# A change to a kernel

A Trainium2 kernel in raw Bass. Each change is traced through the code before it is run; then its result is given, and at the end why.

## The inputs

The reference program's inputs, by name, type and shape:

~~~text
x: float32 [64, 64, 1024]
itok_B_78_3631: int32 [64]
itok_B_0_7: int32 [64]
itok_B_2182_4065: int32 [64]
_lenS: int32 [64]
L0_cond_log_dt: float32 [64]
L0_cond_C: float32 [64, 64, 2]
L0_cond_log_A_real: float32 [64, 64]
L0_cond_A_imag: float32 [64, 64]
L0_cond_D: float32 [64]
L1_cond_W_sess: float32 [8, 64, 128]
L1_cond_b_sess: float32 [8, 128]
L1_cond_W2: float32 [128, 64]
L1_cond_b2: float32 [64]
~~~

## The kernel

This version passes the check below. Parts that the changes do not touch are left out, as marked.

~~~python
import math
from contextlib import ExitStack
import concourse.bass as bass
from concourse import mybir
F32 = mybir.dt.float32
F32R = mybir.dt.float32r
I32 = mybir.dt.int32
F16 = mybir.dt.float16
ALU = mybir.AluOpType
ACT = mybir.ActivationFunctionType
B, C, T = 64, 64, 1024
N = 64
HID, SESS = 128, 8
P = 128
HALF = T // 2
CH = T // P
DUOS = CH // 2
SPLIT = CH - 3
RAD = 32
KPAD = T + P
QUAD = 4
ROUNDS = C // QUAD
AHEAD = 2
HELD = 4
GROUP = 8
BODIES = C // GROUP
PAIRS = C // 2
PG = GROUP // 2
STEPS = 2 * PAIRS
LEAD = 3
EARLY = C - 16
XRING = 6
DIRECT = C - 4
ZRING = 4
MAGIC = 1.5 * 2.0 ** 23
TURN = 6.283185
INV_TURN = 1.0 / (2.0 * math.pi)
LN2_HI = 0.693359375
LN2_LO = math.log(2.0) - LN2_HI
def need(eng, sem, value):
    if isinstance(value, int) and value <= 0:
        return
    eng.wait_ge(sem, value)
def build_program(nc, x, len1, sid, len2, chans, log_dt, cc, log_a, a_imag, dskip, w_sess, b_sess, w2, b2, out):
    kr = nc.dram_tensor("kr", (C, KPAD), F32, kind="Internal").ap()
    xcd = nc.dram_tensor("xcd", (B, C, T), F32, kind="Internal").ap()
# ... lines 47 to 49 left out
    def chunk_rows(rows, q, h, g):
        view = bass.AP(rows.tensor, 0, [[2 * T, PAIRS], [T, 2], [P, 2], [C * T, B], [2 * P, DUOS], [1, P]])
        return view[bass.ds(q, 1), h, g ^ h].rearrange("q b m t -> (q b) m t")
    ctx = ExitStack()
    with ctx:
        def sb(name, shape, dt=F32):
            return ctx.enter_context(nc.sbuf_tensor(name, shape, dt))
        def sem(name):
            return ctx.enter_context(nc.semaphore(name))
        ident = sb("ident", [P, P])
        row_t = sb("row_t", [P, T], F16)
        len1_i = sb("len1_i", [P, 1], I32)
        limit = sb("limit", [P, 2])
# ... lines 63 to 84 left out
        small = sb("small", [C, 18, N])
        stack = sb("stack", [C, 4, P])
# ... lines 87 to 105 left out
        wl = sb("wl", [P, 4, T], F32R)
        xh = sb("xh", [P, 2, 2, CH * B], F32R)
        xl = sb("xl", [P, 2, 2, CH * B], F32R)
        xf = sb("xf", [P, 2, 2, CH * B])
        xc = sb("xc", [P, PG, T])
        hid = wf[:, 4:8].rearrange("p k (b t) -> p k b t", b=2)
        tmask = sb("tmask", [P, 2, HALF], F16)
        z = sb("z", [P, ZRING, T])
        def xf_of(q):
            return xc[:, q - 2, :].rearrange("p (h t) -> p h t", h=2) if 2 <= q < HELD else xf[:, q % 2]
        wb = sb("wb", [P, PAIRS, HID])
        ws = sb("ws", [P, SESS, HID])
        row_i = xc[:, PG - 1, :].bitcast(I32)
        ps_t = ctx.enter_context(nc.psum_tensor("ps_t", [P, 2, 512], F32))
        ps_y = ctx.enter_context(nc.psum_tensor("ps_y", [P, 4, 512], F32))
        ps_k = ctx.enter_context(nc.psum_tensor("ps_k", [P, 2, 512], F32))
        ps_o = ps_t
        ps_row = ps_k
        ps_first = [ps_t[:], ps_y[:, 0:2, :], ps_y[:, 2:4, :], ps_t[:]]
        ps_h = ps_y[:].rearrange("p (s b) t -> p s b t", b=2)
        in_ld = sem("in_ld")
        in_la = sem("in_la")
        in_ai = sem("in_ai")
        in_len1 = sem("in_len1")
        in_ints = sem("in_ints")
        in_sids = sem("in_sids")
        in_late = sem("in_late")
        in_d = sem("in_d")
        ident_done = sem("ident_done")
        iota_done = sem("iota_done")
        exps_done = sem("exps_done")
        d_zero = sem("d_zero")
        chain = sem("chain")
        abs_done = sem("abs_done")
        red_half = sem("red_half")
        sin_half = sem("sin_half")
        coef_done = sem("coef_done")
        stack_done = sem("stack_done")
        par_t = sem("par_t")
        par_done = sem("par_done")
        mag_arg = sem("mag_arg")
        mag_done = sem("mag_done")
        half_done = sem("half_done")
        maker = sem("maker")
        wave_arg = sem("wave_arg")
        wave_done = sem("wave_done")
        sum_done = sem("sum_done")
        e_done = sem("e_done")
        k_done = sem("k_done")
        krow_done = sem("krow_done")
        k_pad = sem("k_pad")
        k_stored = sem("k_stored")
        onehot_done = sem("onehot_done")
        bias_mm = sem("bias_mm")
        limit_done = sem("limit_done")
        tables_done = sem("tables_done")
        x_loaded = [sem(f"x_loaded{n}") for n in range(XRING)]
        w_loaded = [sem(f"w_loaded{n}") for n in range(PG)]
        w_first = [sem(f"w_first{n}") for n in range(4)]
        early_rows = sem("early_rows")
        late_rows = sem("late_rows")
        xt_done = sem("xt_done")
        xf_done = sem("xf_done")
        xh_done = sem("xh_done")
        xl_done = sem("xl_done")
        wh_odd = sem("wh_odd")
# ... lines 172 to 180 left out
        xc_loaded = [sem(f"xc_loaded{n}") for n in range(PG)]
        in_ws = sem("in_ws")
        wb_masked = sem("wb_masked")
        row_done = sem("row_done")
# ... lines 185 to 193 left out
        def load_rows(queue, b, channels, done):
            queue.dma_start(xc[b * C + channels.start:b * C + channels.stop, 0:2, :], xc_pairs[b, channels, 0:2, :]
                            ).then_inc(done, 16)
        def store_part(queue, q, h, g):
            queue.dma_start(chunk_rows(xcd, q, h, g), xin[g * B:(g + 1) * B, q % XRING, h]
                            ).then_inc(y_stored[q % XRING], 16)
        def move_part(queue, c, g, n):
            h = c % 2
            to = xc[c:c + C + 1:C, n, :].rearrange("b (m v t) -> b m v t", v=2, t=P)[:, :, g ^ h, :]
            queue.dma_start(to, xin[g * B + 2 * n:g * B + 2 * n + 2, (c // 2) % XRING, h]
                            ).then_inc(direct_rows[n], 16)
        def finish_last(queue, g):
            for h in range(2):
                queue.wait_ge(y_done, C - 1 + h)
                move_part(queue, C - 2 + h, g, 0)
                if h == 0:
                    move_part(queue, C - 2 + h, g, 1)
                store_part(queue, PAIRS - 1, h, g)
                if h == 1:
                    move_part(queue, C - 2 + h, g, 1)
        def stores_of(n, pairs):
            return 64 * len(range(n, pairs, XRING))
        block = ctx.enter_context(nc.Block())
        def bodies_of(body):
            for i in range(BODIES):
                body(i)
        def blocks(w, n, odd):
            own = w[:, n, :].rearrange("p (m v t) -> p m v t", v=2, t=P)
            return own[:, :, 1, :] if odd else own[:, 1:, 0, :]
        def krows(j):
            return j if j <= AHEAD else AHEAD + (j - AHEAD) * QUAD
        def makes(i):
            return not isinstance(i, int) or i < BODIES - 1
        def pair_exists(i, k):
            return not isinstance(i, int) or PG * i + k < PAIRS
        def decays_left(i):
            return not isinstance(i, int) or i + 2 < BODIES
        MAKER = 5
        def angles(eng, own_engine, j):
            TT, TS = own_engine.tensor_tensor, own_engine.tensor_scalar
            own = par[:, 0, bass.ds(j * QUAD, QUAD)]
            need(eng, e_done, j * 1)
            TT(turns[:], own.unsqueeze(1).unsqueeze(3).to_broadcast([P, 2, QUAD, RAD]),
               exps[:].unsqueeze(2).to_broadcast([P, 2, QUAD, RAD]), ALU.mult).then_inc(maker, 1)
            eng.wait_ge(maker, j * MAKER + 1)
            TS(nearest[:, 0:2], turns[:], phase[:, 0:1], MAGIC, ALU.add, ALU.add).then_inc(maker, 1)
            TS(nearest[:, 2], turns[:, 1], phase[:, 1:2], MAGIC, ALU.add, ALU.add).then_inc(maker, 1)
        def decay_arguments(own_engine, own, done):
            own_engine.tensor_tensor(
                mag[:, :, own, :], par[:, 1, own].unsqueeze(1).unsqueeze(3).to_broadcast([P, 2, GROUP, RAD]),
                exps[:].unsqueeze(2).to_broadcast([P, 2, GROUP, RAD]), ALU.mult).then_inc(done, 1)
        @block.sync
        def _(sp):
            sp.dma_start(ld[:], log_dt.rearrange("(h a) -> h a", a=1)).then_inc(in_ld, 16)
            sp.dma_start(la[:], log_a).then_inc(in_la, 16)
            def load_w(i, k):
                if k % 2 == 0:
                    sp.wait_ge(k_stored, i * 32 + (16 * (k // 2) + 16))
                src = toeplitz[bass.ds(i * GROUP + 2 * k, 2)].rearrange("h s c -> s h c")
                sp.dma_start(wf[:, 2 * (k % PG):2 * (k % PG) + 2, :], src).then_inc(w_loaded[k % PG], 16)
            def store_kernels(j):
                sp.wait_ge(krow_done, krows(j + 1))
                sp.dma_start(kr[bass.ds(j * QUAD, QUAD), 0:T].rearrange("h (a b) -> h a b", b=RAD),
                             krow[:]).then_inc(k_stored, 16)
            def store_y(i, k):
                for h in range(2):
                    sp.wait_ge(y_done, i * GROUP + (2 * k + h + 1))
                    for g in range(2):
                        store_part(sp, i * PG + k, h, g)
            def load_first_x(k):
                for h in range(2):
                    for g in range(2):
                        sp.dma_start(xin[g * B:(g + 1) * B, k, h], chunk_rows(x, k, h, g)).then_inc(x_loaded[k], 16)
# ... lines 267 to 270 left out
                             bass.AP(dskip.tensor, q, [[C, 1], [QUAD, ROUNDS], [1, 1]]),
                             allow_slow_non_contiguous=True).then_inc(in_d, 16)
            sp.dma_start(kr[:, T:KPAD], zrow[:]).then_inc(k_pad, 16)
            sp.dma_start(len1_i[:], bass.AP(len1.tensor, 0, [[0, 2], [1, B], [1, 1]])).then_inc(in_len1, 16)
            load_first_x(1)
            load_first_x(3)
            sp.wait_ge(k_pad, 16)
            store_kernels(0)
            sp.wait_ge(k_stored, 16)
            for n in range(4):
                to, own = (w.rearrange("p (m v t) -> p m v t", v=2, t=P)[:, :, 1 - n % 2, :]
                           for w in (wf[:, n // 2, :], toeplitz[n // 2]))
                sp.dma_start(to, own).then_inc(w_first[n], 16)
            load_w(0, 1)
            store_kernels(1)
            load_w(0, 2)
            def load_tables():
                for n, v in enumerate((len2, chans, sid)):
                    sp.dma_start(ints[:, n, :], bass.AP(v.tensor, 0, [[0, P], [1, B]])).then_inc(in_ints, 16)
                sp.dma_start(sids[:], sid.rearrange("(a b) -> a b", a=1)).then_inc(in_sids, 16)
                sp.dma_start(bs[:], b_sess).then_inc(in_late, 16)
                sp.dma_start(w2_s[:], w2).then_inc(in_late, 16)
                for b in range(2):
                    sp.dma_start(ws[b * C:(b + 1) * C], w_sess.rearrange("s c n -> c s n")).then_inc(in_ws, 16)
                sp.dma_start(b2_col[:], bass.AP(b2.tensor, 0, [[0, 2], [1, C], [1, 1]])).then_inc(in_late, 16)
            def body1(i):
                for k in range(PG):
                    if pair_exists(i, k + 2) and not (isinstance(i, int) and i == 0 and k == 0):
                        load_w(i, k + 2)
                    if not (isinstance(i, int) and (i == 0 and k == 0 or i == BODIES - 1 and k == PG - 1)):
                        store_y(i - (k == 0), (k - 1) % PG)
                    if k % 2 == 1 and makes(i):
                        store_kernels(i * 2 + (k // 2 + AHEAD))
                    if i == 0 and k == 1:
                        load_tables()
                    if isinstance(i, int) and i == BODIES - 1 and k == 1:
                        sp.wait_ge(tables_done, 1)
                        for n in range(XRING):
                            sp.wait_ge(y_stored[n], stores_of(n, EARLY // 2))
                        load_rows(sp, 0, slice(0, EARLY), early_rows)
            bodies_of(body1)
            store_y(BODIES - 1, PG - 2)
            finish_last(sp, 0)
            for n in range(XRING):
                sp.wait_ge(y_stored[n], stores_of(n, PAIRS))
            def load_pair(q):
                need(sp, out_done, 2 * (q - PG) + 2)
                sp.dma_start(xc[:, q % PG, :], xc_rows[q * P:(q + 1) * P, :]).then_inc(xc_loaded[q % PG], 16)
            def store_pair(q):
                sp.wait_ge(out_done, 2 * q + 2)
                sp.dma_start(out_rows[q * P:(q + 1) * P, :], z[:, q % ZRING, :]).then_inc(stored[q % ZRING], 16)
# ... lines 322 to 333 left out
            for n in range(ZRING):
                sp.wait_ge(stored[n], 16 * (PAIRS // ZRING + (n == (PAIRS - 1) % ZRING)))
        @block.gpsimd
        def _(pool):
            nc.gpsimd.memset(dplace[:], 0.0)
            nc.gpsimd.memset(zrow[:], 0.0).then_inc(d_zero, 1)
            nc.gpsimd.memset(ones[:], 1.0).then_inc(ident_done, 1)
            pool.wait_ge(ident_done, 1)
            nc.gpsimd.affine_select(out=ident[:], in_=ones[:], compare_op=ALU.is_equal, fill=0.0, base=0,
                                    pattern=[[-1, P]], channel_multiplier=1).then_inc(ident_done, 1)
            nc.gpsimd.iota(exps_i[:, 0, :], pattern=[[-1, RAD]], base=RAD - 1, channel_multiplier=0).then_inc(iota_done, 1)
            nc.gpsimd.iota(exps_i[:, 1, :], pattern=[[-RAD, RAD]], base=RAD * (RAD - 1),
                           channel_multiplier=0).then_inc(iota_done, 1)
            pool.wait_ge(iota_done, 2)
            nc.gpsimd.tensor_copy(exps[:], exps_i[:]).then_inc(exps_done, 1)
            s = [small[:, n, :] for n in range(18)]
            c_re, c_im = ccs[:, :, 0], ccs[:, :, 1]
            pool.wait_ge(in_ai, 32)
            pool.wait_ge(abs_done, 1)
            for n, one, two in ((11, s[0], s[0]), (12, ai[:], ai[:]), (13, c_re, s[0]), (14, c_im, ai[:]),
                                (15, c_re, ai[:]), (16, c_im, s[0])):
                nc.gpsimd.tensor_tensor(s[n], one, two, ALU.mult).then_inc(coef_done, 1)
            pool.wait_ge(coef_done, 6)
            nc.gpsimd.tensor_tensor(s[11], s[11], s[12], ALU.add).then_inc(coef_done, 1)
            nc.gpsimd.tensor_tensor(s[14], s[14], s[13], ALU.subtract).then_inc(coef_done, 1)
            nc.gpsimd.tensor_tensor(s[15], s[15], s[16], ALU.add).then_inc(coef_done, 1)
            pool.wait_ge(exps_done, 1)
            pool.wait_ge(par_done, 1)
            pool.wait_ge(chain, 1)
            angles(pool, nc.gpsimd, 0)
            pool.wait_ge(half_done, 1)
            nc.gpsimd.tensor_tensor(s[3], s[17], s[12], ALU.mult).then_inc(coef_done, 1)
            nc.gpsimd.tensor_tensor(s[4], s[10], s[16], ALU.mult).then_inc(coef_done, 1)
            pool.wait_ge(coef_done, 11)
            nc.gpsimd.tensor_tensor(stack[:, 2, 0:N], s[3], s[4], ALU.subtract)
            nc.gpsimd.tensor_tensor(stack[:, 2, N:P], s[4], s[3], ALU.subtract).then_inc(stack_done, 1)
            pool.wait_ge(in_d, 64)
            pool.wait_ge(unit_done, 1)
            nc.gpsimd.tensor_scalar(dplace[:, :, RAD - 1], dplace[:, :, RAD - 1], unit[:], None, ALU.add
                                    ).then_inc(d_ready, 1)
            pool.wait_ge(e_done, 1)
            decay_arguments(nc.gpsimd, slice(GROUP, 2 * GROUP), mag_arg)
            nc.gpsimd.iota(duo_i[:], pattern=[[2 * P, DUOS], [1, P]], base=0, channel_multiplier=0).then_inc(iota_done, 1)
            nc.gpsimd.iota(row_i, pattern=[[1, T]], base=0, channel_multiplier=0).then_inc(iota_done, 1)
            for n in range(2):
                pool.wait_ge(iota_done, 4 + n)
                nc.gpsimd.iota(chan_i[n * C:(n + 1) * C, :], pattern=[[0, 1]], base=0,
                               channel_multiplier=1).then_inc(iota_done, 1)
            pool.wait_ge(iota_done, 6)
            nc.gpsimd.iota(sess_i[:], pattern=[[0, 1]], base=0, channel_multiplier=1).then_inc(iota_done, 1)
            def pick_weights(i, k):
                pair = bass.ds(i * PG + k, 1)
                for b in range(2):
                    own = slice(b * C, (b + 1) * C)
                    own_sid = pool.value_load(sids[0:1, bass.ds(i * GROUP + (2 * k + b), 1)], min_val=0, max_val=SESS - 1)
                    nc.gpsimd.tensor_tensor(wb[own, pair, :], ws[own, bass.ds(own_sid, 1), :],
                                            cols[own, pair, 2:3].to_broadcast([C, 1, HID]), ALU.mult
                                            ).then_inc(wb_masked, 1)
                    pool.wait_ge(wb_masked, i * GROUP + (2 * k + b + 1))
            def body1(i):
                for k in range(PG):
                    pool.wait_ge(y_done, i * GROUP + (2 * k + 1))
                    if k == 0 and decays_left(i):
                        decay_arguments(nc.gpsimd, bass.ds(i * GROUP + 2 * GROUP, GROUP), mag_arg)
                    if i == 1 and k == 0:
                        pool.wait_ge(tables_done, 1)
                        pool.wait_ge(in_sids, 16)
                        pool.wait_ge(in_ws, 32)
                    if i == BODIES - 1:
                        for n in range(2 * k, 2 * k + 2):
                            pick_weights(i - 1 + n // PG, n % PG)
                    elif i > 0:
                        pick_weights(i - 1, k)
            bodies_of(body1)
            for k in range(STEPS - 1):
                pool.wait_ge(z_done, k + 1)
                m, half = k // 2, slice((k % 2) * HALF, (k % 2 + 1) * HALF)
                nc.gpsimd.tensor_tensor(z[:, m % ZRING, half], z[:, m % ZRING, half], xc[:, m % PG, half], ALU.add
                                        ).then_inc(out_done, 1)
        @block.scalar
        def _(act):
            def load_x(i, k):
                slot = (i * PG + k) % XRING
                need(act, y_stored[slot], 64 * ((i * PG + k) // XRING))
                for h in range(2):
                    for g in range(2):
                        act.dma_start(xin[g * B:(g + 1) * B, slot, h], chunk_rows(x, i * PG + k, h, g)
                                     ).then_inc(x_loaded[slot], 16)
            act.dma_start(ai[:], a_imag).then_inc(in_ai, 16)
            act.dma_start(ccs[:], cc).then_inc(in_ai, 16)
            act.wait_ge(in_la, 16)
            nc.scalar.activation(small[:, 0, :], la[:], ACT.Exp).then_inc(abs_done, 1)
            load_x(0, 2)
            def waves(j):
                act.wait_ge(wave_arg, j * 2 + 1)
                nc.scalar.activation(wave[:, 0:2], wave[:, 0:2], ACT.Sin, scale=-TURN, bias=phase[:, 2:3]
                                     ).then_inc(wave_done, 1)
                act.wait_ge(wave_arg, j * 2 + 2)
                nc.scalar.activation(wave[:, 2], wave[:, 2], ACT.Sin, scale=-TURN, bias=phase[:, 3:4]
                                     ).then_inc(wave_done, 1)
            def decays(own, arg, count):
                act.wait_ge(arg, count)
                nc.scalar.activation(mag[:, :, own, :], mag[:, :, own, :], ACT.Exp).then_inc(mag_done, 1)
            def first_decays(j):
                for h in range(j * QUAD, (j + 1) * QUAD):
                    last = nc.scalar.activation(mag[:, :, h, :], exps[:], ACT.Exp, scale=par[:, 1, h:h + 1])
                last.then_inc(mag_done, 1)
            def copy_x(q):
                act.wait_ge(xt_done, q + 1)
                nc.scalar.copy(xf_of(q), ps_first[q] if q < HELD else ps_t[:]).then_inc(xf_done, 1)
            def split_x(i, k):
                q = i * PG + k
                if q >= HELD:
                    act.wait_ge(xt_done, q + 1)
                need(act, conv_done, 2 * q - 2)
                if q >= HELD:
                    copy_x(q)
                    nc.scalar.copy(xh[:, q % 2], ps_t[:]).then_inc(xh_done, 1)
                    return
                act.wait_ge(xf_done, q + 1)
                nc.scalar.copy(xh[:, q % 2], xf_of(q)).then_inc(xh_done, 1)
            act.wait_ge(exps_done, 1)
            act.wait_ge(par_done, 1)
            first_decays(0)
            act.wait_ge(red_half, 1)
            nc.scalar.activation(small[:, 5, :], stack[:, 1, 0:N], ACT.Tanh, scale=0.5).then_inc(sin_half, 1)
            nc.scalar.activation(small[:, 6:8, :], small[:, 3:5, :], ACT.Sin, scale=TURN).then_inc(sin_half, 1)
            copy_x(0)
            split_x(0, 0)
            waves(0)
            first_decays(1)
            decays(slice(GROUP, 2 * GROUP), mag_arg, 1)
            waves(1)
            copy_x(1)
            def split_w(i, k):
                need(act, w_loaded[(k // 2) % PG], i * 16 + (16 * (k // GROUP) + 16) - 16 * ((k // 2) % PG == 0))
                need(act, conv_done, i * GROUP + (k // 2 * 2 - 2))
                nc.scalar.copy(wh[:, k % 4, P:], wf[:, k % GROUP, P:]).then_inc(wh_done, 1)
            for n in range(2):
                act.wait_ge(w_first[2 * n], 16)
                nc.scalar.copy(blocks(wh, n, True), blocks(wf, n, True)).then_inc(wh_odd, 1)
                act.wait_ge(w_first[2 * n + 1], 16)
                nc.scalar.copy(blocks(wh, n, False), blocks(wf, n, False)).then_inc(wh_done, 1)
                if n == 0:
                    copy_x(2)
            split_x(0, 1)
            def body1(i):
                for k in range(PG):
                    if pair_exists(i, k + 2) and i + k // 2 > 0:
                        load_x(i, k + 2)
                    if pair_exists(i, k + 1):
                        if i + k > 0:
                            split_x(i, k + 1)
                        split_w(i, 2 * (k + 1))
                        if k % 2 == 0 and makes(i) and i + k > 0:
                            waves(i * 2 + (k // 2 + AHEAD))
                        split_w(i, 2 * (k + 1) + 1)
                        if i + k == 0:
                            waves(AHEAD)
                            copy_x(3)
                    if isinstance(i, int) and i == BODIES - 1 and k == 1:
                        act.wait_ge(tables_done, 1)
                        for n in range(XRING):
                            act.wait_ge(y_stored[n], stores_of(n, EARLY // 2))
                        load_rows(act, 1, slice(0, EARLY), early_rows)
                    if k == 2 and decays_left(i):
                        decays(bass.ds(i * GROUP + 2 * GROUP, GROUP), mag_arg, i + 2)
# ... lines 501 to 503 left out
            act.wait_ge(tables_done, 1)
            nc.scalar.copy(ps_row[:], row_t[:].rearrange("p (n t) -> p n t", n=2)).then_inc(row_done, 1)
            nc.scalar.activation(gelu_first[:], cols[:, 0, 0:1], ACT.Gelu)
            for c in range(DIRECT, C - 2):
# ... lines 508 to 523 left out
        def _(dve):
            steps = [0]
            def link(ins):
                steps[0] += 1
                ins.then_inc(chain, 1)
                dve.wait_ge(chain, steps[0])
# ... lines 530 to 537 left out
            link(last)
            s = [small[:, n, :] for n in range(18)]
            c_re, c_im = ccs[:, :, 0], ccs[:, :, 1]
            TT, TS, STT = nc.vector.tensor_tensor, nc.vector.tensor_scalar, nc.vector.scalar_tensor_tensor
            def reduce(j):
                dve.wait_ge(maker, j * MAKER + 2)
                STT(wave[:, 0:2], nearest[:, 0:2], MAGIC, turns[:], ALU.subtract, ALU.subtract).then_inc(wave_arg, 1)
                dve.wait_ge(maker, j * MAKER + 3)
                STT(wave[:, 2], nearest[:, 2], MAGIC, turns[:, 1], ALU.subtract, ALU.subtract).then_inc(wave_arg, 1)
            dve.wait_ge(ident_done, 2)
            nc.vector.tensor_reduce(unit[:], ident[:, RAD - 1::RAD], mybir.AxisListType.X, ALU.add).then_inc(unit_done, 1)
            whole, rem, poly = tiny[:, 0:1], tiny[:, 1:2], tiny[:, 2:3]
            dve.wait_ge(in_ld, 16)
            link(TS(whole, ld[:], 1.0 / math.log(2.0), MAGIC, ALU.mult, ALU.add))
            link(TS(whole, whole, -MAGIC, -126.0, ALU.add, ALU.max))
            link(STT(rem, whole, -LN2_HI, ld[:], ALU.mult, ALU.add))
            link(STT(rem, whole, -LN2_LO, rem, ALU.mult, ALU.add))
            TS(power[:], whole, 127.0, 2.0 ** 23, ALU.add, ALU.mult)
            square, fourth = terms[:, 8:9], terms[:, 9:10]
            twos, lines = terms[:, 10:12], small[:, 1, 0:4]
            TT(square, rem, rem, ALU.mult)
            link(STT(lines, terms[:, 1:8:2], rem, terms[:, 0:8:2], ALU.mult, ALU.add))
            TT(fourth, square, square, ALU.mult)
            link(STT(twos, lines[:, 1:4:2], square, lines[:, 0:4:2], ALU.mult, ALU.add))
            link(STT(poly, twos[:, 1:2], fourth, twos[:, 0:1], ALU.mult, ALU.add))
            link(TT(dt_c[:], poly, power[:].bitcast(F32), ALU.mult))
            dve.wait_ge(in_ai, 32)
            dve.wait_ge(abs_done, 1)
            twice = [C, 2, N]
            for n, v, scale in ((1, s[0], -1.0), (0, ai[:], INV_TURN)):
                TS(stack[:, n, :].rearrange("c (v n) -> c v n", v=2), v.unsqueeze(1).to_broadcast(twice), dt_c[:], scale,
                   ALU.mult, ALU.mult).then_inc(stack_done, 1)
            dve.wait_ge(stack_done, 2)
            freq = stack[:, 0, 0:N]
            TS(s[8], freq, 0.5, MAGIC, ALU.mult, ALU.add)
            link(TS(s[10], freq, 0.5, 0.25, ALU.mult, ALU.add))
            TS(s[9], s[10], MAGIC, -MAGIC, ALU.add, ALU.add)
            link(TS(s[8], s[8], -MAGIC, None, ALU.add))
            dve.wait_ge(par_t, 1)
            nc.vector.tensor_copy(par[:, 0:2], ps_k[:, 1, 0:2 * C].rearrange("p (q h) -> p q h", q=2)
                                  ).then_inc(par_done, 1)
            STT(s[3], freq, 0.5, s[8], ALU.mult, ALU.subtract)
            TT(s[4], s[10], s[9], ALU.subtract).then_inc(red_half, 1)
            dve.wait_ge(coef_done, 9)
            nc.vector.reciprocal(s[11], s[11])
            dve.wait_ge(sin_half, 1)
            link(TS(s[12], s[5], -1.0, 1.0, ALU.mult, ALU.add))
            nc.vector.reciprocal(s[12], s[12])
            STT(s[17], s[14], 2.0, s[11], ALU.mult, ALU.mult)
            link(STT(s[10], s[15], -2.0, s[11], ALU.mult, ALU.mult))
            link(STT(s[13], s[5], 2.0, s[12], ALU.mult, ALU.mult))
            dve.wait_ge(sin_half, 2)
            STT(s[14], s[6], 2.0, s[6], ALU.mult, ALU.mult)
            link(STT(s[15], s[6], 2.0, s[7], ALU.mult, ALU.mult))
            STT(s[8], s[13], 1.0, s[14], ALU.add, ALU.mult)
            link(STT(s[16], s[13], 1.0, s[15], ALU.add, ALU.mult))
            TT(s[12], s[13], s[8], ALU.subtract).then_inc(half_done, 1)
            dve.wait_ge(half_done, 1)
            TT(s[5], s[17], s[16], ALU.mult)
            link(TT(s[6], s[10], s[12], ALU.mult))
            TT(stack[:, 3, 0:N], s[5], s[6], ALU.add)
            STT(stack[:, 3, N:P], s[5], -1.0, s[6], ALU.mult, ALU.subtract).then_inc(stack_done, 1)
            reduce(0)
            dve.wait_ge(par_t, 2)
            nc.vector.tensor_copy(par[:, 2:4], ps_k[:, 1, 2 * C:4 * C].rearrange("p (q h) -> p q h", q=2)
                                  ).then_inc(par_done, 1)
            def factors(j):
                hs = bass.ds(j * QUAD, QUAD)
                dve.wait_ge(wave_done, j * 2 + 2)
                need(dve, k_done, j * 1)
                for n in (1, 2):
                    TT(wave[:, n], wave[:, n], par[:, n + 1, hs].unsqueeze(2).to_broadcast([P, QUAD, RAD]), ALU.mult
                       ).then_inc(maker, 1)
                TT(e1[:], wave[:, 0], mag[:, 0, hs, :], ALU.mult)
                dve.wait_ge(maker, j * MAKER + 5)
                TT(wave[:, 1], wave[:, 1], wave[:, 2], ALU.add).then_inc(sum_done, 1)
                need(dve, sum_done, j)
                TT(e2[:], wave[:, 1], mag[:, 1, hs, :], ALU.mult).then_inc(e_done, 1)
            def first_factors():
                four = [P, QUAD, RAD]
                dve.wait_ge(mag_done, 1)
                dve.wait_ge(par_done, 2)
                for n in range(2):
                    last = TT(turns[:, n], mag[:, 1, 0:QUAD, :], par[:, 2 + n, 0:QUAD].unsqueeze(2).to_broadcast(four), ALU.mult)
                link(last)
                dve.wait_ge(wave_done, 2)
                for n in range(2):
                    TT(wave[:, 1 + n], wave[:, 1 + n], turns[:, n], ALU.mult).then_inc(maker, 1)
                TT(e1[:], wave[:, 0], mag[:, 0, 0:QUAD, :], ALU.mult).then_inc(e_done, 1)
            def finish_kernels(j):
                dve.wait_ge(k_done, j + 1)
                need(dve, k_stored, j * 16)
                if j < AHEAD:
                    TT(krow[:], ps_k[:, 0, 0:RAD], dplace[:, j, :], ALU.add).then_inc(krow_done, 1)
                    return
                for q in range(QUAD):
                    own = slice(q * RAD, (q + 1) * RAD)
                    TT(krow[own, :], ps_k[own, 0, own], dplace[own, j, :], ALU.add).then_inc(krow_done, 1)
            def split_x(i, k):
                q = i * PG + k
                dve.wait_ge(xf_done, q + 1)
                dve.wait_ge(xh_done, q + 1)
                nc.vector.tensor_tensor(xl[:, k % 2], xf_of(q), xh[:, k % 2], ALU.subtract).then_inc(xl_done, 1)
            first_factors()
            dve.wait_ge(d_ready, 1)
            finish_kernels(0)
            angles(dve, nc.vector, 1)
            reduce(1)
            split_x(0, 0)
            dve.wait_ge(in_len1, 16)
            for n in range(2):
                for g in range(2):
                    TS(limit[g * B:(g + 1) * B, n:n + 1], len1_i[g * B:(g + 1) * B, :], -float(P * (g != n)), None,
                       ALU.add).then_inc(limit_done, 1)
            dve.wait_ge(mag_done, 2)
            factors(1)
            finish_kernels(1)
            def keep_masks():
                dve.wait_ge(iota_done, 3)
                dve.wait_ge(limit_done, 4)
                for n in range(2):
                    TS(keep[:, n], duo_i[:].rearrange("p m t -> p (m t)"), limit[:, n:n + 1], None, ALU.is_lt
                       ).then_inc(limit_done, 1)
            def tables():
                dve.wait_ge(iota_done, 7)
                dve.wait_ge(in_ints, 48)
                nc.vector.tensor_copy(row_t[:], row_i)
                nc.vector.tensor_copy(chan_of[:], chan_i[:])
                nc.vector.tensor_copy(sess_of[:], sess_i[:])
                link(nc.vector.tensor_copy(ints_f[:], ints[:]))
                TS(onehot[:], ints_f[0:SESS, 2, :], sess_of[:], None, ALU.is_equal).then_inc(onehot_done, 1)
                for n in range(2):
                    part = slice(n * C, (n + 1) * C)
                    own = ints_f[part].rearrange("p v (q b) -> p v q b", b=2)
                    nc.vector.tensor_copy(cols[part, :, 3], own[:, 0, :, n])
                    last = TS(cols[part, :, 2], own[:, 1, :, n], chan_of[part, :], None, ALU.is_gt)
                link(last)
            def split_w(i, k):
                dve.wait_ge(wh_done, i * GROUP + (k + 1))
                nc.vector.tensor_tensor(wl[:, k % 4, P:], wf[:, k % GROUP, P:], wh[:, k % 4, P:],
                                        ALU.subtract).then_inc(wl_done, 1)
            def keep_y(i, k):
                nc.vector.copy_predicated(
                    xin[:, (i * PG + k // 2) % XRING, k % 2].rearrange("p m t -> p (m t)"), keep[:, k % 2],
                    ps_y[:, k % 4, ::-1]).then_inc(y_done, 1)
            def keep_pair(i, k):
                for h in range(2):
                    dve.wait_ge(conv_done, i * GROUP + (2 * k + h + 1))
                    keep_y(i, 2 * k + h)
            for n in range(2):
                dve.wait_ge(wh_odd, n + 1)
                TT(blocks(wl, n, True), blocks(wf, n, True), blocks(wh, n, True), ALU.subtract).then_inc(wl_odd, 1)
                dve.wait_ge(wh_done, n + 1)
                TT(blocks(wl, n, False), blocks(wf, n, False), blocks(wh, n, False), ALU.subtract).then_inc(wl_done, 1)
                if n == 0:
                    keep_masks()
            split_x(0, 1)
            dve.wait_ge(limit_done, 6)
            def body1(i):
                for k in range(PG):
                    j = i * 2 + (k // 2 + AHEAD)
                    if k % 2 == 0 and makes(i):
                        angles(dve, nc.vector, j)
                        reduce(j)
                    if pair_exists(i, k + 1):
                        if i + k > 0:
                            split_x(i, k + 1)
                        split_w(i, 2 * (k + 1))
                        if i + k < 2:
                            split_w(i, 2 * (k + 1) + 1)
                    if k % 2 == 0 and makes(i):
                        if k == 0:
                            dve.wait_ge(mag_done, i + 3)
                        factors(j)
                    if k % 2 == 1 and makes(i):
                        finish_kernels(j)
                    if pair_exists(i, k + 1) and i + k > 1:
                        split_w(i, 2 * (k + 1) + 1)
                    keep_pair(i, k)
                    if i == 1 and k == 0:
                        tables()
                    if i == 1 and k == 2:
                        dve.wait_ge(bias_mm, 1)
                        nc.vector.tensor_copy(cols[:, :, 0:2], ps_k[:, 1, 0:B].rearrange("p (q b) -> p q b", b=2)
                                              ).then_inc(tables_done, 1)
            bodies_of(body1)
# ... lines 724 to 726 left out
            def time_mask(k):
                need(dve, z_done, k - 1)
                nc.vector.tensor_scalar(tmask[:, k % 2, :], ps_row[:, k % 2, :], cols[:, k // 2, 3:4], None, ALU.is_lt
                                        ).then_inc(tmask_done, 1)
            time_mask(0)
            for k in range(STEPS):
# ... lines 733 to 737 left out
                if k % 2 == 0:
                    need(dve, stored[m], 16 * (k // (2 * ZRING)))
                nc.vector.scalar_tensor_tensor(z[:, m, half], ps_o[:, k % 2, :], b2_col[:], tmask[:, k % 2, :],
                                               ALU.add, ALU.mult).then_inc(z_done, 1)
            dve.wait_ge(z_done, STEPS)
            last = (PAIRS - 1) % ZRING
            TT(z[:, last, HALF:], z[:, last, HALF:], xc[:, PG - 1, HALF:], ALU.add).then_inc(last_out, 1)
        @block.tensor
        def _(pe):
            def transpose_x(i, k):
                q = i * PG + k
                if q == HELD - 1 or q >= HELD:
                    pe.wait_ge(xh_done, q if q >= HELD else 1)
                to_ps = ps_first[q] if q < HELD else ps_t
                slot = q % XRING
                pe.wait_ge(x_loaded[slot], 64 * (q // XRING) + 64)
                for h in range(2):
                    for m in range(DUOS):
                        to = m if h == 0 else DUOS - 1 - m
                        last = nc.tensor.transpose(to_ps[:, h, to * P:(to + 1) * P], xin[:, slot, h, m, :], ident[:])
                last.then_inc(xt_done, 1)
            def kernels(j):
                pe.wait_ge(e_done, j + 1)
                need(pe, krow_done, krows(j))
                if j >= AHEAD:
                    nc.tensor.matmul(ps_k[:, 0, 0:QUAD * RAD], e2[:].rearrange("p q a -> p (q a)"),
                                     e1[:].rearrange("p q b -> p (q b)"), start=True, stop=True).then_inc(k_done, 1)
                    return
                for q in range(QUAD):
                    terms_of = (wave[:, 1, q, :], wave[:, 2, q, :]) if j == 0 else (e2[:, q, :],)
                    for n, v in enumerate(terms_of):
                        last = nc.tensor.matmul(ps_k[RAD * q:RAD * (q + 1), 0, 0:RAD], v, e1[:, q, :],
                                                start=(n == 0), stop=(n == len(terms_of) - 1))
                last.then_inc(k_done, 1)
            pe.wait_ge(ident_done, 2)
            for n in range(2):
                pe.wait_ge(stack_done, 2 * n + 2)
                if n == 1:
                    pe.wait_ge(par_done, 1)
                for q in (2 * n, 2 * n + 1):
                    last = nc.tensor.transpose(ps_k[:, 1, q * C:(q + 1) * C], stack[:, q, :], ident[0:C, 0:C])
                last.then_inc(par_t, 1)
                if n == 0:
                    transpose_x(0, 0)
            kernels(0)
            for k in range(1, HELD):
                transpose_x(0, k)
            kernels(1)
            nc.tensor.matmul(ps_k[:, 1, 0:2 * P], ident[:], xf[:, 0, 0, 0:2 * P], start=True, stop=True)
            def conv(i, k):
                xs = k % 2
                pe.wait_ge(xl_done, i * PG + (k + 1))
                if i == 0 and k < 2:
                    pe.wait_ge(xf_done, k + 2)
                need(pe, y_done, i * GROUP + (2 * k - 2))
                def lags(w, n, c, duos):
                    own = w[:, n, :].rearrange("p (m v t) -> p m v t", v=2, t=P)
                    return own[:, (c + 1) // 2:(c + 1) // 2 + duos, (c + 1) % 2, :]
                def duo_product(h, c):
                    duos = (CH - c) // 2
                    dst = ps_y[:, 2 * (k % 2) + h, 0:duos * P].rearrange("p (m t) -> p m t", t=P)
                    cols = slice(c * B, (c + 2) * B) if h == 0 else slice((CH - 2 - c) * B, (CH - c) * B)
                    if c >= SPLIT:
                        return nc.tensor.matmul(dst, xf_of(i * PG + k)[:, h, cols], lags(wf, 2 * k + h, c, duos),
                                                start=False, stop=(c == CH - 2))
                    for t, (w, v) in enumerate(((wh, xh), (wl, xh), (wh, xl))):
                        last = nc.tensor.matmul(dst, v[:, xs, h, cols], lags(w, (2 * k + h) % 4, c, duos),
                                                start=(c == 0 and t == 0), stop=False)
                    return last
                def negative(h):
                    first = slice(0, B) if h == 0 else slice((CH - 1) * B, CH * B)
                    nc.tensor.matmul(
                        ps_y[(1 - h) * B:(2 - h) * B, 2 * (k % 2) + h, :].rearrange("p (m t) -> p m t", t=P),
                        xf_of(i * PG + k)[:, h, first], lags(wf, 2 * k + h, -1, DUOS), start=False, stop=False)
                if i + k == 0:
                    for h in range(2):
                        pe.wait_ge(wl_odd, h + 1)
                        for c in (0, 2, 4):
                            duo_product(h, c)
                        pe.wait_ge(wl_done, h + 1)
                        for c in (1, 3):
                            duo_product(h, c)
                        negative(h)
                        for c in range(SPLIT, CH - 1):
                            last = duo_product(h, c)
                        last.then_inc(conv_done, 1)
                    return
                pe.wait_ge(wl_done, i * GROUP + (2 * k + 1))
                for c in range(SPLIT):
                    duo_product(0, c)
                if i == 0 and k == 1:
                    kernels(AHEAD)
                pe.wait_ge(wl_done, i * GROUP + (2 * k + 2))
                duo_product(1, 0)
                for h in range(2):
                    negative(h)
                for c in range(SPLIT, CH - 1):
                    last = duo_product(0, c)
                last.then_inc(conv_done, 1)
                for c in range(1, CH - 1):
                    last = duo_product(1, c)
                last.then_inc(conv_done, 1)
            def body1(i):
                for k in range(PG):
                    if pair_exists(i, k + 1) and i * PG + k + 1 >= HELD:
                        transpose_x(i, k + 1)
                    if k % 2 == 1 and makes(i) and i + k > 1:
                        kernels(i * 2 + (k // 2 + AHEAD))
                    conv(i, k)
                    if i == 1 and k == 1:
                        pe.wait_ge(onehot_done, 1)
                        pe.wait_ge(in_late, 48)
                        nc.tensor.matmul(ps_k[:, 1, 0:B], bs[:], onehot[:], start=True, stop=True).then_inc(bias_mm, 1)
            bodies_of(body1)
            pe.wait_ge(xl_done, PAIRS)
            for _ in range(3):
                nc.tensor.matmul(ps_o[:, 0, :], ident[:], xf[:, 0, 0, :], start=True, stop=True)
            pe.wait_ge(y_done, C)
            pe.wait_ge(wb_masked, (BODIES - 1) * GROUP)
            def hidden(k):
                q, half = k // 2, slice((k % 2) * HALF, (k % 2 + 1) * HALF)
                need(pe, hid_done, 2 * (k - 2) + 2)
                if k % 2 == 0 and q == PAIRS - PG:
                    pe.wait_ge(wb_masked, B)
                if k == 0:
                    pe.wait_ge(early_rows, 32)
                    pe.wait_ge(late_rows, 32)
                    pe.wait_ge(direct_rows[0], 128)
                elif k == 2:
                    pe.wait_ge(direct_rows[1], 128)
                elif k % 2 == 0 and q > 1:
                    pe.wait_ge(xc_loaded[q % PG], 16 * (q // PG + (q % PG > 1)))
                for b in range(2):
                    own = slice(b * C, (b + 1) * C)
# ... lines 872 to 874 left out
            def outputs(k):
                pe.wait_ge(hid_done, 2 * k + 2)
                need(pe, z_done, k - 1)
                for b in range(2):
                    last = nc.tensor.matmul(ps_o[b * C:(b + 1) * C, k % 2, :], w2_s[:], hid[:, k % 4, b, :],
                                            start=True, stop=True)
                last.then_inc(mm2_done, 1)
# ... lines 882 to 889 left out
_INS = ["x", "itok_B_78_3631", "itok_B_0_7", "itok_B_2182_4065", "_lenS", "L0_cond_log_dt", "L0_cond_C",
        "L0_cond_log_A_real", "L0_cond_A_imag", "L0_cond_D", "L1_cond_W_sess", "L1_cond_b_sess", "L1_cond_W2",
        "L1_cond_b2"]
def kernel(**inputs):
# ... lines 894 to 898 left out
    for name in _INS:
        a = np.ascontiguousarray(inputs[name])
        arrays[f"in_{name}"] = a
        args.append(nc.dram_tensor(f"in_{name}", a.shape, mybir.dt.from_np(a.dtype), kind="ExternalInput").ap())
    args.append(nc.dram_tensor("out_0", (B, C, T), F32, kind="ExternalOutput").ap())
    x, len1, sid, len2, chans, log_dt, cc, log_a, a_imag, dskip, w_sess, b_sess, w2, b2, out = args
# ... lines 905 to 908 left out
~~~

## The check

Each version is built for the chip and then run in the instruction-level simulator with its race detector on. The run must end, and the outputs must be finite and agree with the reference within bounds. A version can fail by a data race, a semaphore race, a deadlock, NaN or inf, wrong values, a read of memory that it has not written, or a refusal by the build. The simulator fills memory that was never written with NaN and refuses most reads of bytes that still belong to an earlier tile.

## Change 1, to the kernel above

~~~diff
--- before.py
+++ after.py
@@ -145,7 +145,6 @@
         par_done = sem("par_done")
         mag_arg = sem("mag_arg")
         mag_done = sem("mag_done")
-        half_done = sem("half_done")
         maker = sem("maker")
         wave_arg = sem("wave_arg")
         wave_done = sem("wave_done")
@@ -283,16 +282,15 @@
                 sp.dma_start(to, own).then_inc(w_first[n], 16)
             load_w(0, 1)
             store_kernels(1)
-            load_w(0, 2)
             def load_tables():
                 for n, v in enumerate((len2, chans, sid)):
                     sp.dma_start(ints[:, n, :], bass.AP(v.tensor, 0, [[0, P], [1, B]])).then_inc(in_ints, 16)
                 sp.dma_start(sids[:], sid.rearrange("(a b) -> a b", a=1)).then_inc(in_sids, 16)
                 sp.dma_start(bs[:], b_sess).then_inc(in_late, 16)
                 sp.dma_start(w2_s[:], w2).then_inc(in_late, 16)
-                for b in range(2):
-                    sp.dma_start(ws[b * C:(b + 1) * C], w_sess.rearrange("s c n -> c s n")).then_inc(in_ws, 16)
                 sp.dma_start(b2_col[:], bass.AP(b2.tensor, 0, [[0, 2], [1, C], [1, 1]])).then_inc(in_late, 16)
+            load_tables()
+            load_w(0, 2)
             def body1(i):
                 for k in range(PG):
                     if pair_exists(i, k + 2) and not (isinstance(i, int) and i == 0 and k == 0):
@@ -302,7 +300,8 @@
                     if k % 2 == 1 and makes(i):
                         store_kernels(i * 2 + (k // 2 + AHEAD))
                     if i == 0 and k == 1:
-                        load_tables()
+                        for b in range(2):
+                            sp.dma_start(ws[b * C:(b + 1) * C], w_sess.rearrange("s c n -> c s n")).then_inc(in_ws, 16)
                     if isinstance(i, int) and i == BODIES - 1 and k == 1:
                         sp.wait_ge(tables_done, 1)
                         for n in range(XRING):
@@ -361,12 +360,6 @@
             pool.wait_ge(par_done, 1)
             pool.wait_ge(chain, 1)
             angles(pool, nc.gpsimd, 0)
-            pool.wait_ge(half_done, 1)
-            nc.gpsimd.tensor_tensor(s[3], s[17], s[12], ALU.mult).then_inc(coef_done, 1)
-            nc.gpsimd.tensor_tensor(s[4], s[10], s[16], ALU.mult).then_inc(coef_done, 1)
-            pool.wait_ge(coef_done, 11)
-            nc.gpsimd.tensor_tensor(stack[:, 2, 0:N], s[3], s[4], ALU.subtract)
-            nc.gpsimd.tensor_tensor(stack[:, 2, N:P], s[4], s[3], ALU.subtract).then_inc(stack_done, 1)
             pool.wait_ge(in_d, 64)
             pool.wait_ge(unit_done, 1)
             nc.gpsimd.tensor_scalar(dplace[:, :, RAD - 1], dplace[:, :, RAD - 1], unit[:], None, ALU.add
@@ -452,18 +445,19 @@
                     return
                 act.wait_ge(xf_done, q + 1)
                 nc.scalar.copy(xh[:, q % 2], xf_of(q)).then_inc(xh_done, 1)
+            act.wait_ge(stack_done, 2)
+            nc.scalar.activation(small[:, 5, :], stack[:, 1, 0:N], ACT.Tanh, scale=0.5).then_inc(sin_half, 1)
+            act.wait_ge(red_half, 1)
+            nc.scalar.activation(small[:, 6:8, :], small[:, 3:5, :], ACT.Sin, scale=TURN).then_inc(sin_half, 1)
             act.wait_ge(exps_done, 1)
             act.wait_ge(par_done, 1)
             first_decays(0)
-            act.wait_ge(red_half, 1)
-            nc.scalar.activation(small[:, 5, :], stack[:, 1, 0:N], ACT.Tanh, scale=0.5).then_inc(sin_half, 1)
-            nc.scalar.activation(small[:, 6:8, :], small[:, 3:5, :], ACT.Sin, scale=TURN).then_inc(sin_half, 1)
-            copy_x(0)
-            split_x(0, 0)
             waves(0)
             first_decays(1)
             decays(slice(GROUP, 2 * GROUP), mag_arg, 1)
             waves(1)
+            act.wait_ge(xt_done, 1)
+            nc.scalar.copy(xh[:, 0], ps_t[:]).then_inc(xh_done, 1)
             copy_x(1)
             def split_w(i, k):
                 need(act, w_loaded[(k // 2) % PG], i * 16 + (16 * (k // GROUP) + 16) - 16 * ((k // 2) % PG == 0))
@@ -591,11 +585,13 @@
             link(STT(s[15], s[6], 2.0, s[7], ALU.mult, ALU.mult))
             STT(s[8], s[13], 1.0, s[14], ALU.add, ALU.mult)
             link(STT(s[16], s[13], 1.0, s[15], ALU.add, ALU.mult))
-            TT(s[12], s[13], s[8], ALU.subtract).then_inc(half_done, 1)
-            dve.wait_ge(half_done, 1)
-            TT(s[5], s[17], s[16], ALU.mult)
+            link(TT(s[12], s[13], s[8], ALU.subtract))
+            for n, one, two in ((3, s[17], s[12]), (4, s[10], s[16]), (5, s[17], s[16])):
+                TT(s[n], one, two, ALU.mult)
             link(TT(s[6], s[10], s[12], ALU.mult))
-            TT(stack[:, 3, 0:N], s[5], s[6], ALU.add)
+            TT(stack[:, 2, 0:N], s[3], s[4], ALU.subtract)
+            TT(stack[:, 2, N:P], s[4], s[3], ALU.subtract)
+            TT(stack[:, 3, 0:N], s[5], s[6], ALU.add).then_inc(stack_done, 1)
             STT(stack[:, 3, N:P], s[5], -1.0, s[6], ALU.mult, ALU.subtract).then_inc(stack_done, 1)
             reduce(0)
             dve.wait_ge(par_t, 2)
@@ -643,14 +639,11 @@
             finish_kernels(0)
             angles(dve, nc.vector, 1)
             reduce(1)
-            split_x(0, 0)
-            dve.wait_ge(in_len1, 16)
-            for n in range(2):
-                for g in range(2):
-                    TS(limit[g * B:(g + 1) * B, n:n + 1], len1_i[g * B:(g + 1) * B, :], -float(P * (g != n)), None,
-                       ALU.add).then_inc(limit_done, 1)
+            dve.wait_ge(xt_done, 1)
+            nc.vector.tensor_copy(xf[:, 0], ps_t[:]).then_inc(xf_done, 1)
             dve.wait_ge(mag_done, 2)
             factors(1)
+            split_x(0, 0)
             finish_kernels(1)
             def keep_masks():
                 dve.wait_ge(iota_done, 3)
@@ -690,6 +683,11 @@
                 dve.wait_ge(wh_done, n + 1)
                 TT(blocks(wl, n, False), blocks(wf, n, False), blocks(wh, n, False), ALU.subtract).then_inc(wl_done, 1)
                 if n == 0:
+                    dve.wait_ge(in_len1, 16)
+                    for n in range(2):
+                        for g in range(2):
+                            TS(limit[g * B:(g + 1) * B, n:n + 1], len1_i[g * B:(g + 1) * B, :], -float(P * (g != n)), None,
+                               ALU.add).then_inc(limit_done, 1)
                     keep_masks()
             split_x(0, 1)
             dve.wait_ge(limit_done, 6)
@@ -780,9 +778,11 @@
                 if n == 0:
                     transpose_x(0, 0)
             kernels(0)
-            for k in range(1, HELD):
+            for k in range(1, HELD - 1):
                 transpose_x(0, k)
             kernels(1)
+            pe.wait_ge(xf_done, 1)
+            transpose_x(0, HELD - 1)
             nc.tensor.matmul(ps_k[:, 1, 0:2 * P], ident[:], xf[:, 0, 0, 0:2 * P], start=True, stop=True)
             def conv(i, k):
                 xs = k % 2
~~~

### Trace

1. Hunks in order.
 - `half_done` is removed.
 - SP: `load_tables()` moves ahead of `load_w(0, 2)`, and the `ws` loads stay in body 0, k=1.
 - Pool: the products `s[3]`, `s[4]` and `stack[:, 2]` leave (`coef_done` 10 and 11, one `stack_done`).
 - ACT: Tanh and Sin move ahead of `first_decays(0)`, Tanh now behind `stack_done` 2. `copy_x(0)` and `split_x(0, 0)` become one copy `ps_t` to `xh[:, 0]` after `waves(1)`.
 - DVE: takes the pool's products and `stack[:, 2]`.
 - DVE: gains `tensor_copy(xf[:, 0], ps_t[:])` with `xf_done`. `split_x(0, 0)` moves after `factors(1)`, and the limit code moves into the first weight split.
 - PE: `transpose_x(0, 3)` moves after `kernels(1)` and a wait on `xf_done` 1.

2. Is `half_done` still named anywhere? Its wait on pool and both DVE lines are gone from the printed code. The order it gave inside DVE is now `link(TT(s[12], ...))`.

3. Tables. `load_tables` waits on nothing, in either place. The `in_ints` total is 48, `in_sids` 16, `in_late` 48, and `in_ws` still 32 from the two later loads. The readers at i=1 are `tables()`, the PE bias matmul and pool, with the same totals. The targets' declarations are left out, so nothing is concluded about aliases.

4. Coefficients on DVE. `s[3]` and `s[4]` are overwritten after `dve.wait_ge(sin_half, 2)`, so the Sin that reads `small[:, 3:5]` has finished. `s[5]` was last read by the linked `s[13]` step. `s[6]` was last read by the linked `s[15]`, and the link on `s[16]` lies between. The final `link(TT(s[6], ...))` follows the writes of `s[3]`, `s[4]`, `s[5]` on the strict FIFO, so the stack writes read finished data. `coef_done` reaches 9 from pool (6+3), as DVE waits.

5. `stack_done`: 2 from the first DVE loop, then 3 and 4 on the last two stack writes. `stack[:, 2]` is written before them on the same FIFO. PE waits for 2 and 4; both counts close. ACT's new wait for 2 covers `stack[:, 1]`, which Tanh reads. `s[5]` is not touched by DVE before `sin_half` 1.

6. Deadlock? ACT: Tanh needs `stack_done` 2, Sin needs `red_half`. DVE gets `par_t` 1 from PE, raises `par_done` and `red_half`, and then waits for `sin_half`. `first_decays(0)` then raises `mag_done` 1 and `reduce(0)` feeds `waves(0)`. `first_factors` raises `e_done` 1, pool raises `mag_arg`, and `reduce(1)` feeds `waves(1)`. `factors(1)` needs `wave_done` 4 and `mag_done` 2, both available. `split_x(0, 0)` needs `xh_done` 1, which ACT raises after `waves(1)`. PE needs `e_done` 2 for `kernels(1)`, raised in `factors(1)`. No cycle appears.

7. Limit code. The inner `for n` rebinds the outer `n`, but the outer iterator still yields 1 next, and `keep_masks()` uses its own `n`. `limit_done` gets 4 and then 2, matching the waits for 4 and 6.

8. `ps_t` reuse. Can `transpose_x(0, 3)` overwrite `ps_t` while it is being read? ACT's read is covered by `pe.wait_ge(xh_done, q if q >= HELD else 1)`. DVE's read precedes `factors(1)` on its FIFO, and `kernels(1)` waits `e_done` 2 from there. So the bytes are protected even without the new wait.

9. Two readers of `ps_t`. DVE copies both banks after `xt_done` 1 and `reduce(1)`; ACT copies both after `waves(1)`, whose second wait is `wave_arg` 4, raised by the end of `reduce(1)`. Nothing orders the two copies. The DVE copy of 1024 fp32 from PSUM lasts over 1 µs, while ACT needs only a short Sin before starting, so overlap is likely. The Trainium skill's PSUM page says that two different engines on one bank and quadrant collide, reads against reads included. Whether the simulator's detector counts two reads is not shown. This remains a B candidate.

10. `xf_done`. Before, only ACT raised it: `copy_x(0)`, `copy_x(1)` and so on, in order. Now the first count comes from DVE: `nc.vector.tensor_copy(xf[:, 0], ps_t[:]).then_inc(xf_done, 1)`. ACT's `copy_x(1)` still raises the same semaphore. Is ACT's increment ordered after DVE's? `copy_x(1)` waits for `xt_done` 2, raised by PE's `transpose_x(0, 1)`, which follows `kernels(0)` and `e_done` 1. ACT's earlier waits reach `wave_arg` 4, raised by `reduce(1)`, ahead of the DVE copy. No chain leads from the DVE copy to `copy_x(1)`.

11. The waits on it, by hand. `pe.wait_ge(xf_done, 1)` and DVE's `dve.wait_ge(xf_done, q + 1)` with q=0 both ask for 1. Two unordered increments exist, DVE's for slot 0 and ACT's for slot 1, and either can raise the count from 0 to 1. A finished `copy_x(1)` alone can satisfy the value.

12. Does another order rescue it? PE already has DVE's copy through `e_done` 2, and DVE has its own through FIFO and the waits inside `factors(1)`. The data therefore stay right; values should not differ. The semaphore use can still be ambiguous for a waiter that does not know DVE's copy. Compare `stack_done` in the passing code, where pool and DVE raised it unordered but PE waited for the full 4. Here the waits are for partial counts.

13. Later waits: `conv` for `xf_done` 2 and 3 and `split_x(0, 1)` for 2. ACT's `split_x(0, 1)` follows `copy_x(2)`, so two ACT increments exist by then and 2 can also be reached without DVE's. For the data DVE's FIFO again covers slot 0.

14. Weighing. Values, counts and progress hold. Two hazards are left: unordered reads of the same PSUM banks by ACT and DVE, and `xf_done` raised by two unordered engines under ACT's wait for 2 in `split_x(0, 1)`. The second follows, for ACT's wait for 2, from the printed waits on every schedule; the first depends on whether reads are counted against reads. The forecast is a semaphore race on `xf_done`, with the bank conflict second.

Verdict before the run: it fails with a semaphore race (chance of passing: 23 in 100).

### Result

The version failed with a data race.

~~~text
PsumBankConflict: PSUM bank conflict (core 0): Activation READ(ps_t) and the earlier DVE READ(ps_t) both use PSUM bank 0, partitions 0-31, and nothing orders them: the earlier instruction is DVE instruction #71 and engine Activation is only synchronized with DVE instructions through #70.
Prior Instruction I-2856 : DVE TensorCopy wait:S[xt_done]>=1 out=[dt.float32@xf_set:[[2048, 128], [1, 1024]]] in=[dt.float32@ps_t_set:[[1024, 128], [1, 1024]]]  update:S[xf_done]++1
Current Instruction I-1899 : ACT TensorCopy wait:S[xt_done]>=1 out=[dt.float32r@xh_set:[[2048, 128], [1, 1024]]] in=[dt.float32@ps_t_set:[[1024, 128], [1, 1024]]]  update:S[xh_done]++1
~~~

## Trying a fix

Step 9 found it: DVE #71, I-2856, and ACT I-1899 both read `ps_t`, bank 0, and ACT knows DVE only through #70. ACT must wait for `xf_done` 1 before copying; that also puts `copy_x(1)` behind DVE's increment, curing step 10's fault.

~~~diff
--- before.py
+++ after.py
@@ -458,4 +458,5 @@
             waves(1)
             act.wait_ge(xt_done, 1)
+            act.wait_ge(xf_done, 1)
             nc.scalar.copy(xh[:, 0], ps_t[:]).then_inc(xh_done, 1)
             copy_x(1)
~~~

ACT's read now follows DVE's on both banks, and every ACT increment of `xf_done` follows the wait that took DVE's, so the waits for 1, 2 and 3 count a fixed order. The new wait closes no cycle: DVE's copy needs `xt_done` 1 and `reduce(1)`, and `waves(1)` stands before the wait. What remains is a fault hidden behind this one, likely in the earlier table loads, whose buffers are declared in left-out lines. Chance of passing: 87 in 100.

The patched version passed the check.

The pass shows the two reads ordered, and the patch cures the fault. It fixes DVE as the first reader and holds ACT's later work until DVE's copy ends; `act.wait_ge(xt_done, 1)` is now redundant. "ACT must wait" is too strong: DVE waiting for `xh_done` 1 would order the reads too, but not the `xf_done` increments. No run isolated that semaphore, the table-load worry was a guess at left-out lines, and nothing ran on a chip.

## Why change 1 failed

The rule that decides the case is on the Trainium skill's PSUM page: two different engines in one bank and quadrant conflict, reads against reads included. Before the change, ACT alone read the first pair from this tile, in `copy_x(0)`, and that pair's `xh` and `xl` were made from the SBUF copy. On a chip the harm comes when the reads overlap: status 1004 and mostly wrong data. Whether they overlap is not shown.

The trace in hindsight. Step 9 found the exact pair but left it as a candidate: "Whether the simulator's detector counts two reads is not shown." The page cited in that step counts reads against reads, and its remark that nothing orders the two copies already held before the run. Step 14 then ranked the conflict second as conditional; the missing order is as certain as that of `xf_done`. Its forecast of a semaphore race was wrong: the run reported a data race. "Values, counts and progress hold" is too strong for the values: if the two reads overlap on a chip, they can return wrong data, and step 12's "The data therefore stay right" leaves this out too.

Step 9's "overlap is likely" is also unsupported. It counts only a short Sin, but ACT must also run `first_decays(1)` and `decays` before `waves(1)`, so it may reach its copy after DVE's has ended.

The `xf_done` suspicion follows from the code for ACT's wait for 2 in step 13, not for the waits for 1, which PE and DVE reach already knowing DVE's copy; but the run stopped at the bank conflict, so no run reported it. The patched version does not have it: ACT waits for `xf_done` 1, which only DVE's copy can have raised by then, before `copy_x(1)` adds its own increment.

To carry over. When a change gives a PSUM tile a second reader on another engine, look for a wait that orders the two reads, because ScalarE and VectorE reads of one bank and quadrant conflict even though neither writes.
